# A change to a kernel

A Trainium2 kernel in Tile. Each change is traced through the code before it is run; then its result is given, and at the end why.

## The inputs

The reference program's inputs, by name, type and shape:

~~~text
r_token_idx: int32 [16384, 32]
r_mh1_idx: int32 [16384, 20]
r_mh2_idx: int32 [16384, 20]
r_mh3_idx: int32 [16384, 20]
r_oh1_idx: int32 [16384]
r_oh2_idx: int32 [16384]
r_oh3_idx: int32 [16384]
r_oh4_idx: int32 [16384]
L0_rec_word_emb: float32 [50000, 300]
L0_rec_emb_mh1: float32 [1000, 64]
L0_rec_emb_mh2: float32 [5000, 64]
L0_rec_emb_mh3: float32 [10000, 64]
L0_rec_emb_oh1: float32 [100, 64]
L0_rec_emb_oh2: float32 [50, 64]
L0_rec_emb_oh3: float32 [20, 64]
L0_rec_emb_oh4: float32 [1000, 64]
L0_rec_wide_mh1: float32 [1000, 1]
L0_rec_wide_mh2: float32 [5000, 1]
L0_rec_wide_mh3: float32 [10000, 1]
L0_rec_wide_oh1: float32 [100, 1]
L0_rec_wide_oh2: float32 [50, 1]
L0_rec_wide_oh3: float32 [20, 1]
L0_rec_wide_oh4: float32 [1000, 1]
L0_rec_W1: float32 [748, 1024]
L0_rec_b1: float32 [1024]
L0_rec_W2: float32 [1024, 512]
L0_rec_b2: float32 [512]
L0_rec_W3: float32 [512, 256]
L0_rec_b3: float32 [256]
L0_rec_Wd: float32 [256, 1]
L0_rec_bd: float32 [1]
~~~

## The kernel

This version passes the check below.

~~~python
from contextlib import ExitStack
import concourse.bass as bass
import concourse.tile as tile
from concourse import mybir
from concourse.masks import make_identity
from concourse._compat import with_exitstack
F32 = mybir.dt.float32
BF16 = mybir.dt.bfloat16
FP8 = mybir.dt.float8e3
I32 = mybir.dt.int32
U32 = mybir.dt.uint32
U16 = mybir.dt.uint16
U8 = mybir.dt.uint8
SIZES = {F32: 4, I32: 4, U32: 4, BF16: 2, U16: 2, FP8: 1, U8: 1}
AF = mybir.ActivationFunctionType
ALU = mybir.AluOpType
AX = mybir.AxisListType
P = 128
N_TOK, TOK_D = 32, 300
N_MH, EMB = 20, 64
ROW = EMB + 1
D1, D2, D3 = 1024, 512, 256
TOK_GROUP = 2
TOK_LAG = 3
TOK_BUFS = 6
HOT_BUFS = 2
LANES = 8
WAKE = 27
EARLY = 3
BLOCK = 256
LAYER_TILES = 3
TWOS, ONES = 12, 8
SLOTS = 2 * LAYER_TILES
FRONT_STEPS = 24
FRONT_PACE = 2.0
TILE_STEPS = 10.4
TILE_STEPS_SUMS = 8.5
TILE_STEPS_LAST = 9.0
STORE_LAG = 2
HALF = P // 2
UPPER = 256.0
COUNT = 64.0
N_SMALL = 3 * N_MH + 4
ONEHOT = 6
SPLIT = 7
PART = 3 * SPLIT
STEPS = -(-HALF // ONEHOT)
TABLE_PACE = 1.5
LAYER_TIME = 2.5
SMALL = ("e1", "o4", "e2", "e3", "o1", "o2", "o3")
WIDE_IN_FRONT = ("mh1", "mh3", "oh2", "oh4")
COLUMN = {f: k * ROW for k, f in enumerate(("e1", "e2", "e3", "o1", "o2", "o3", "o4"))}
TOK_AT = 7 * ROW
WIDE_AT = COLUMN["o4"]
G_COLS = TOK_AT + TOK_D
IDX_MH = N_TOK
IDX_COLS = N_TOK + N_SMALL
class Instruction:
    __slots__ = ("emit", "sequencer", "stream", "tick", "waits", "known", "signals", "value", "batch")
    def __init__(self, emit, sequencer, stream):
        self.emit, self.sequencer, self.stream = emit, sequencer, stream
        self.signals = False
        self.batch = [self]
    def knows(self, stream):
        return self.tick if stream == self.stream else self.known.get(stream, 0)
class Queue:
    def __init__(self, program, name, engine):
        self.program, self.name, self.engine = program, name, engine
    def __getattr__(self, method):
        def record(*args, **operands):
            aps = [x for x in args if isinstance(x, bass.AP)]
            named = {k: x for k, x in operands.items() if isinstance(x, bass.AP)}
            outs = [named.pop("out")] if "out" in named else [aps.pop(0)]
            call = getattr(self.engine, method)
            return self.program.record(
                lambda: call(*args, **operands), self.name, self.name, aps + list(named.values()), outs
            )
        return record
class Program:
    def __init__(self, tc):
        self.tc, self.nc = tc, tc.nc
        self.engines = {
            "PE": self.nc.tensor,
            "DVE": self.nc.vector,
            "ACT": self.nc.scalar,
            "POOL": self.nc.gpsimd,
            "SP": self.nc.sync,
        }
        self.tensor, self.vector, self.scalar, self.gpsimd = (
            Queue(self, name, self.engines[name]) for name in ("PE", "DVE", "ACT", "POOL")
        )
        self.streams, self.in_order, self.ticks, self.members = {}, [], [], []
        for name in ("PE", "DVE", "ACT", "POOL"):
            self.stream(name, True)
        self.known = {name: {} for name in self.engines}
        self.accesses, self.program = {}, []
        self.lanes = 0
        self.taken = {}
    def stream(self, name, in_order=False):
        if name not in self.streams:
            self.streams[name] = len(self.in_order)
            self.in_order.append(in_order)
            self.ticks.append(0)
            self.members.append([])
        return self.streams[name]
    @staticmethod
    def region(ap):
        size = SIZES[ap.dtype]
        pitch = size_of(ap.tensor)
        at = int(ap.offset) * size
        p0, b0 = divmod(at, pitch)
        dims = [(int(step), int(n)) for step, n in ap.ap]
        span = sum((n - 1) * abs(step) for step, n in dims[1:])
        return p0, p0 + dims[0][1], b0, b0 + (span + 1) * size
    def record(self, emit, sequencer, stream, reads, writes, clear=(), batch=None):
        ins = Instruction(emit, sequencer, self.stream(stream))
        if batch is not None:
            batch.append(ins)
            ins.batch = batch
        needed = {}
        def need(other):
            other = other.batch[-1]
            if other.batch is ins.batch:
                return
            if other.stream == ins.stream and stream == "PE":
                return
            best = needed.get(other.stream)
            if best is None or best.tick < other.tick:
                needed[other.stream] = other
        regions = [(self.region(ap), ap.tensor.name, False) for ap in reads if on_chip(ap)]
        regions += [(self.region(ap), ap.tensor.name, True) for ap in writes if on_chip(ap)]
        for (p0, p1, b0, b1), name, write in regions:
            for (q0, q1, c0, c1, wrote, _), other in self.accesses.get(name, {}).items():
                if (write or wrote) and p0 < q1 and q0 < p1 and b0 < c1 and c0 < b1:
                    need(other)
            if name in self.taken and not write and sequencer != "PE":
                banks, bank = self.taken.pop(name)
                banks.free.append(bank)
        for other in clear:
            need(other)
        known = self.known[sequencer]
        waits = [o for s, o in needed.items() if known.get(s, 0) < o.tick]
        waits = [
            o
            for o in waits
            if not any(d is not o and d.knows(o.stream) >= o.tick for d in waits)
        ]
        if waits:
            known = dict(known)
            for o in waits:
                for s, tick in o.known.items():
                    if known.get(s, 0) < tick:
                        known[s] = tick
                known[o.stream] = max(known.get(o.stream, 0), o.tick)
                o.signals = True
            self.known[sequencer] = known
        ins.waits = waits
        self.ticks[ins.stream] += 1
        ins.tick = self.ticks[ins.stream]
        ins.known = known
        self.members[ins.stream].append(ins)
        for region, name, write in regions:
            p0, p1, b0, b1 = region
            held = self.accesses.setdefault(name, {})
            if write:
                for key in [
                    k for k in held if p0 <= k[0] and k[1] <= p1 and b0 <= k[2] and k[3] <= b1
                ]:
                    if held[key] is not ins:
                        del held[key]
        for region, name, write in regions:
            self.accesses[name][(*region, write, ins.stream)] = ins
        self.program.append(ins)
        return ins
    def dma(self, queue, lane=None, **operands):
        name = "SP" if queue is self.nc.sync else "ACT"
        clear = ()
        if lane is None:
            lane = f"lane{self.lanes % LANES}"
            self.lanes += 1
            before = self.members[self.stream(lane)]
            clear = before[-1:]
        out, in_ = operands["out"], operands["in_"]
        return self.record(lambda: queue.dma_start(**operands), name, lane, [in_], [out], clear)
    def gather(self, lane, out, table, index, batch, buffer):
        def emit():
            return self.nc.gpsimd.indirect_dma_start(
                out=out,
                out_offset=None,
                in_=table,
                in_offset=bass.IndirectOffsetOnAxis(ap=index, axis=0),
            )
        return self.record(emit, "POOL", lane, [index], [out if batch else buffer], batch=batch)
    def emit(self, last):
        semaphores = {}
        counts = [0] * len(self.in_order)
        def semaphore(s):
            if s not in semaphores:
                name = next(n for n, k in self.streams.items() if k == s)
                semaphores[s] = self.tc.alloc_semaphore(f"sem_{name}")
            return semaphores[s]
        for s, ordered in enumerate(self.in_order):
            if any(not ordered or i.signals for i in self.members[s]):
                semaphore(s)
        def wait(engine, waits):
            for k in range(0, len(waits), 2):
                ins = engine.wait_ge(semaphore(waits[k].stream), waits[k].value)
                for o in waits[k + 1 : k + 2]:
                    ins.wait_op(semaphore(o.stream), o.value, "sem-ge")
        with self.tc.tile_critical():
            for ins in self.program:
                engine, waits = self.engines[ins.sequencer], ins.waits
                wait(engine, waits[1:])
                made = ins.emit()
                for o in waits[:1]:
                    made.wait_op(semaphore(o.stream), o.value, "sem-ge")
                s = ins.stream
                if not self.in_order[s]:
                    counts[s] += 16
                    made.then_inc(semaphore(s), 16)
                elif ins.signals:
                    counts[s] += 1
                    made.then_inc(semaphore(s), 1)
                ins.value = counts[s]
                assert counts[s] < 32768
            wait(self.engines["SP"], last)
def size_of(tensor):
    n = 1
    for d in list(tensor.shape)[1:]:
        n *= int(d)
    return n * SIZES[tensor.dtype]
def on_chip(ap):
    return ap.space in (bass.MemoryType.SB, bass.MemoryType.PSUM)
class Banks:
    def __init__(self, program, pool, shape, name, bufs):
        self.program = program
        self.free = [
            pool.tile(shape, F32, name=f"{name}{k}", tag=f"{name}{k}") for k in range(bufs)
        ]
    def next(self):
        if not self.free:
            self.flush()
        bank = self.free.pop(0)
        self.program.taken[bank.tensor.name] = (self, bank)
        return bank
class Ring:
    def __init__(self, pool, shape, dtype, name, bufs):
        self.all = [
            pool.tile(shape, dtype, name=f"{name}{k}", tag=f"{name}{k}") for k in range(bufs)
        ]
        self.used = 0
    def next(self):
        self.used += 1
        return self.all[(self.used - 1) % len(self.all)]
    @property
    def slot(self):
        return (self.used - 1) % len(self.all)
@with_exitstack
def kernel_body(
    ctx: ExitStack,
    tc: tile.TileContext,
    idx: bass.AP,
    word: bass.AP,
    mh1: bass.AP,
    mh2: bass.AP,
    mh3: bass.AP,
    oh1: bass.AP,
    oh2: bass.AP,
    oh3: bass.AP,
    oh4: bass.AP,
    w1: bass.AP,
    b1: bass.AP,
    w2: bass.AP,
    b2: bass.AP,
    w3: bass.AP,
    b3: bass.AP,
    wd: bass.AP,
    bd: bass.AP,
    out: bass.AP,
):
    nc = tc.nc
    B = out.shape[0]
    NSUB, N = BLOCK // P, LAYER_TILES * P
    M1, M2, M3 = D1 // P, D2 // P, D3 // P
    NK = 6
    tables = {"e1": mh1, "o4": oh4, "e2": mh2, "e3": mh3, "o1": oh1, "o2": oh2, "o3": oh3}
    slices, n_h = {}, 0
    for f in SMALL:
        n = -(-tables[f].shape[0] // P)
        slices[f] = (n_h, n_h + n)
        n_h += n
    program = Program(tc)
    core, nc = nc, program
    pool = ctx.enter_context(tc.tile_pool(name="sbuf", bufs=1))
    psum = ctx.enter_context(tc.tile_pool(name="psum", bufs=1, space=bass.MemoryType.PSUM))
    def tile_of(shape, dtype, name):
        return pool.tile(shape, dtype, name=name, tag=name)
    tokp = Ring(pool, [P, TOK_GROUP * TOK_D], F32, "tok_rows", TOK_BUFS)
    idxp = Ring(pool, [P, NSUB, N_TOK], I32, "it", 4)
    ix_tile = tile_of([P, 2, N_SMALL], I32, "ix")
    low_tile = tile_of([P, max(2 * N_SMALL, n_h)], I32, "low")
    keys_tile = tile_of([P, max(4 * N_SMALL, n_h)], BF16, "keys")
    scp = Ring(pool, [P, P, 2, 2], BF16, "sc", 2)
    ohp = Ring(pool, [P, 2 * ONEHOT, n_h], BF16, "hot", HOT_BUFS)
    cp = Ring(pool, [P, n_h, HALF], U16, "cnt", 2)
    gp = Ring(pool, [P, G_COLS], F32, "g", 3)
    wp = Ring(pool, [P, 1], F32, "wide", 2)
    x_ring = tile_of([P, SLOTS, NK, P], F32, "x")
    shared = {
        "even": tile_of([P, max(M2 * N, PART * ROW)], F32, "even"),
        "odd": tile_of([P, max(M1 * N, PART * ROW)], F32, "odd"),
    }
    ps_h = Banks(program, psum, [P, 512], "ph", 2)
    ps_c = Banks(program, psum, [P, 2, 512], "pc", 2)
    pg_tile = psum.tile([P, 512], F32, name="pg", tag="pg")
    own = psum.tile([P, 512], F32, name="own", tag="own")
    chunk_rows = [
        [(0, 300, 428)],
        [(0, 428, 556)],
        [(0, 556, 684)],
        [(1, 684, 748), (1 + EMB, 0, TOK_D - 2 * P)],
        [(0, TOK_D - 2 * P, TOK_D - P)],
        [(0, TOK_D - P, TOK_D)],
    ]
    chunk_k = [max(at + b - a for at, a, b in rows) for rows in chunk_rows]
    chunk_at = [1, 1 + 2 * ROW, 1 + 4 * ROW, WIDE_AT, G_COLS - 2 * P, G_COLS - P]
    N_EARLY = 3
    def sync_dma(**operands):
        return program.dma(core.sync, **operands)
    ident = tile_of([P, P], F32, "ident")
    make_identity(nc, ident)
    ident_bf = tile_of([P, P], BF16, "ident_bf")
    nc.vector.tensor_copy(ident_bf, ident)
    scale = tile_of([P, NK], F32, "scale")
    nc.vector.memset(scale, 1.0)
    nc.vector.memset(scale[:, 0:1], 1.0 / N_MH)
    nc.vector.memset(scale[0:EMB, 1:2], 1.0 / N_MH)
    nc.vector.memset(scale[:, 4:6], 1.0 / N_TOK)
    nc.vector.tensor_reduce(scale[:, 3:4], ident[:, 0 : 1 + EMB], AX.X, ALU.add)
    nc.vector.tensor_scalar(
        scale[:, 3:4], scale[:, 3:4], 1.0 - 1.0 / N_TOK, 1.0 / N_TOK, op0=ALU.mult, op1=ALU.add
    )
    tok_sum = own[:, 128 : 128 + TOK_D]
    iota_i = low_tile[:, 0:n_h]
    nc.gpsimd.iota(iota_i, pattern=[[1, n_h]], base=0, channel_multiplier=0)
    iota_s = keys_tile[:, 0:n_h]
    nc.vector.tensor_copy(iota_s, iota_i)
    nc.vector.tensor_copy(own[:, 0 : n_h // 2], iota_s.bitcast(F32))
    iota = own[:, 0 : n_h // 2].bitcast(BF16)
    first = tile_of([P, 1, N_SMALL], I32, "first")
    lookups = [("e1", N_MH), ("e2", N_MH), ("e3", N_MH), ("o1", 1), ("o2", 1), ("o3", 1), ("o4", 1)]
    at = 0
    for f, n in lookups:
        nc.vector.memset(first[:, :, at : at + n], slices[f][0])
        at += n
    terms = tile_of([P, n_h, 3 * ROW], BF16, "terms")
    early_use = gp.all[-1]
    minus_count = early_use[:, 0 : P // 2].bitcast(BF16)
    nc.vector.tensor_single_scalar(minus_count, ident, -1.0 / COUNT, op=ALU.mult)
    zeros = early_use[:, P // 2 : P // 2 + ROW]
    nc.vector.memset(zeros, 0.0)
    def load_tables(part0, tag):
        raw = shared[tag][:, 0 : PART * ROW].rearrange("p (h d) -> p h d", d=ROW)
        for f in SMALL:
            table, (h0, h1) = tables[f], slices[f]
            full, rest = divmod(table.shape[0], P)
            a, b = max(h0, part0), min(h0 + full, part0 + PART)
            if a < b:
                sync_dma(
                    out=raw[:, a - part0 : b - part0, :],
                    in_=table[(a - h0) * P : (b - h0) * P, :].rearrange("(h p) d -> p h d", p=P),
                )
            if rest and part0 <= h0 + full < part0 + PART:
                sync_dma(out=raw[rest:P, h0 + full - part0, :], in_=zeros[rest:P, :])
                sync_dma(out=raw[0:rest, h0 + full - part0, :], in_=table[full * P :, :])
        return raw
    def convert_tables():
        tags = ("even", "odd")
        parts = range(0, n_h, PART)
        raws = [load_tables(parts[k], tags[k]) for k in range(2)]
        yield
        pieces = []
        for k, part0 in enumerate(parts):
            for at in range(part0, min(part0 + PART, n_h), SPLIT):
                pieces.append((k, at, min(at + SPLIT, part0 + PART, n_h)))
        def term(p, c):
            _, a, b = pieces[p]
            return terms[:, a:b, c * ROW : (c + 1) * ROW]
        def rows(p):
            k, a, b = pieces[p]
            return raws[k][:, a - parts[k] : b - parts[k], :]
        def make(p, c):
            if c == 0:
                nc.scalar.activation(term(p, 0), rows(p), AF.Copy, scale=COUNT)
                return
            _, a, b = pieces[p]
            left = ps_h.next()[:, 0 : (b - a) * ROW].rearrange("p (h d) -> p h d", d=ROW)
            nc.tensor.matmul(left, ident, rows(p), start=True, stop=False)
            for k in range(c):
                nc.tensor.matmul(left, minus_count, term(p, k), start=False, stop=(k == c - 1))
            nc.scalar.activation(term(p, c), left, AF.Copy, scale=COUNT)
        for step in range(len(pieces) + 2):
            for c in (2, 1, 0):
                if 0 <= step - c < len(pieces):
                    make(step - c, c)
            k, _, b = pieces[min(max(step - 2, 0), len(pieces) - 1)]
            if step >= 2 and b in parts and k + 2 < len(parts):
                raws.append(load_tables(parts[k + 2], tags[k % 2]))
            yield 1
    w1_sb = tile_of([P, NK, D1], F32, "w1_sb")
    w2_sb = tile_of([P, M1, D2], F32, "w2_sb")
    w3_sb = tile_of([P, M2, D3], F32, "w3_sb")
    wd_sb = tile_of([P, M3], F32, "wd_sb")
    b1_sb = tile_of([P, M1], F32, "b1_sb")
    b2_sb = tile_of([P, M2], F32, "b2_sb")
    b3_sb = tile_of([P, M3], F32, "b3_sb")
    bd_sb = tile_of([1, 1], F32, "bd_sb")
    def load_weights():
        nc.vector.memset(w1_sb[0:1, 3, :], 0.0)
        for k, rows in enumerate(chunk_rows):
            for at, a, b in rows:
                sync_dma(out=w1_sb[at : at + b - a, k, :], in_=w1[a:b, :])
        sync_dma(out=w2_sb, in_=w2.rearrange("(k p) m -> p k m", p=P))
        sync_dma(out=w3_sb, in_=w3.rearrange("(k p) m -> p k m", p=P))
        for sb, dram in ((wd_sb, wd), (b1_sb, b1), (b2_sb, b2), (b3_sb, b3), (bd_sb, bd)):
            sync_dma(out=sb, in_=dram)
    g_of = {}
    def features(t):
        if t not in g_of:
            g_of[t] = gp.next()
        return g_of[t]
    tiles_all = B // P
    n_groups = N_TOK // TOK_GROUP
    n_all = B // P * n_groups + TOK_LAG
    summed = set()
    token_indices = {}
    def add_up(t, q, rows):
        a, b = rows
        if q == 0:
            nc.vector.tensor_add(tok_sum, a, b)
        else:
            nc.vector.tensor_add(tok_sum, tok_sum, a)
            to = tok_sum
            if q == n_groups - 1:
                to = features(t)[:, TOK_AT:G_COLS]
                summed.add(t)
            nc.vector.tensor_add(to, tok_sum, b)
    def tokens():
        under_way = []
        for n in range(n_all):
            if n < n_all - TOK_LAG:
                t, q = divmod(n, n_groups)
                it = token_indices[t // NSUB][:, t % NSUB, :].bitcast(U32)
                tok_rows, batch = tokp.next(), []
                rows = []
                for r in range(TOK_GROUP):
                    j = q * TOK_GROUP + r
                    rows.append(tok_rows[:, r * TOK_D : (r + 1) * TOK_D])
                    program.gather(f"gather{tokp.slot}", rows[-1], word, it[:, j : j + 1], batch, tok_rows)
                under_way.append((t, q, rows))
            if n >= TOK_LAG:
                add_up(*under_way.pop(0))
            yield 1
    def load_indices(blk):
        b0 = blk * BLOCK
        it = idxp.next()
        sync_dma(
            out=it, in_=idx[b0 : b0 + BLOCK, 0:N_TOK].rearrange("(s p) c -> p s c", p=P)
        )
        ix = ix_tile
        sync_dma(
            out=ix, in_=idx[b0 : b0 + BLOCK, IDX_MH:IDX_COLS].rearrange("(p f) c -> p f c", f=2)
        )
        token_indices[blk] = it
        return ix
    def lookup_keys(ix):
        low = low_tile[:, 0 : 2 * N_SMALL].rearrange("p (w c) -> p w c", w=2)
        nc.vector.tensor_single_scalar(low, ix, P - 1, op=ALU.bitwise_and)
        nc.vector.tensor_single_scalar(ix, ix, 7, op=ALU.logical_shift_right)
        keys = keys_tile[:, 0 : 4 * N_SMALL].rearrange("p (w c) -> p w c", w=2)
        view = keys.rearrange("p w (f c) -> p w f c", f=2)
        nc.vector.tensor_copy(view[:, 0], low)
        nc.vector.tensor_add(view[:, 1], ix, first.to_broadcast([P, 2, N_SMALL]))
        return keys
    def key_columns(keys):
        two = ps_c.next()
        pk = two[:, 0, 0:P].bitcast(BF16).rearrange("p (w c) -> p w c", w=2)
        for w in range(2):
            nc.tensor.transpose(pk[:, w, :], keys[:, w, :], ident_bf)
        sc = scp.next()
        def evict():
            nc.vector.tensor_copy(
                sc.rearrange("p c w d -> p w c d"), pk.unsqueeze(3).to_broadcast([P, 2, P, 2])
            )
        return sc, evict
    def one_hots(sc, s, i):
        b = i * ONEHOT
        rows = min(ONEHOT, HALF - b)
        hot = ohp.next()
        shape = [P, 2 * rows, n_h // 2, 2]
        at = s * HALF + b
        nc.vector.tensor_tensor(
            hot[:, 0 : 2 * rows, :].rearrange("p i (n d) -> p i n d", d=2),
            iota.rearrange("p (n d) -> p n d", d=2).unsqueeze(1).to_broadcast(shape),
            sc[:, at : at + rows].rearrange("p b w d -> p (b w) d").unsqueeze(2).to_broadcast(shape),
            ALU.is_equal,
        )
        upper = hot.rearrange("p (k w) n -> p k w n", w=2)[HALF:P, 0:rows, 0, 0:P]
        nc.scalar.activation(upper, upper, AF.Copy, scale=UPPER)
        return hot
    def counts(cnt, hot, i):
        b = i * ONEHOT
        rows = min(ONEHOT, HALF - b)
        n = rows // 2
        pc = ps_c.next()
        for k in range(rows):
            at = k % n * n_h
            nc.tensor.matmul(
                pc[:, k // n, at : at + n_h], hot[:, 2 * k, 0:P], hot[:, 2 * k + 1, :], start=True, stop=True
            )
        nc.scalar.activation(
            cnt[:, :, b : b + rows].rearrange("l h (g k) -> l h g k", g=2),
            pc[:, :, 0 : n * n_h].rearrange("l g (k h) -> l h g k", h=n_h),
            AF.Copy,
        )
    def field_columns(g, pair):
        a, b = COLUMN[pair[0]], COLUMN[pair[-1]]
        by_field = g[:, 0:TOK_AT].rearrange("p (f d) -> p f d", d=ROW)
        return by_field[:, a // ROW : b // ROW + 1 : max((b - a) // ROW, 1)]
    def small_sums(t, cnt):
        by_slice = cnt.bitcast(FP8)
        for i in (0, 2, 4, 6):
            pair = SMALL[i : i + 2]
            n = len(pair)
            pg = pg_tile[:, 0 : 2 * 3 * ROW].rearrange("p (f d) -> p f d", f=2)
            def evict(pair=pair, n=n, pg=pg):
                nc.vector.tensor_reduce(
                    field_columns(features(t), pair),
                    pg[:, 0:n, :].rearrange("p f (c d) -> p f d c", c=3),
                    AX.X,
                    ALU.add,
                )
            for j, f in enumerate(pair):
                h0, h1 = slices[f]
                for h in range(h0, h1):
                    nc.tensor.matmul(
                        pg[:, j, :], by_slice[:, h, :], terms[:, h, :], start=(h == h0), stop=(h == h1 - 1)
                    )
                    yield evict if f == pair[-1] and h == h1 - 1 else None
    def wide_term(g):
        wide = wp.next()
        nc.vector.tensor_reduce(
            wide,
            g[:, 2 * ROW - 1 : 8 * ROW - 1].rearrange("p (c d) -> p c d", d=2 * ROW)[:, :, 0:2],
            AX.XY,
            ALU.add,
        )
        nc.vector.tensor_add(g[:, WIDE_AT : WIDE_AT + 1], wide, g[:, 0:1])
    class Block:
        def __init__(self, first, n):
            self.first, self.n, self.missing = first, n * P, NK * n
            at = first % SLOTS
            self.x = x_ring[:, at : at + n]
        def transpose(self, t, ks):
            at = t - self.first
            g = features(t)
            n = 3
            banks = len(ks) // n
            if banks > 1:
                two = ps_c.next()
            else:
                two = ps_h.next()[:, 0 : n * P].unsqueeze(1)
            pt = two[:, :, 0 : n * P].rearrange("p a (c b) -> p a c b", c=n)
            for j, k in enumerate(ks):
                c = chunk_at[k]
                nc.tensor.transpose(pt[:, j // n, j % n, :], g[:, c : c + P], ident)
            self.missing -= len(ks)
            def evict():
                nc.vector.tensor_tensor(
                    self.x[:, at, ks[0] : ks[-1] + 1, :].rearrange("p (a c) b -> p a c b", a=banks),
                    pt,
                    scale[:, ks[0] : ks[-1] + 1]
                    .rearrange("p (a c) -> p a c", a=banks)
                    .unsqueeze(3)
                    .to_broadcast([P, banks, n, P]),
                    ALU.mult,
                )
            return evict
        def chunk(self, k):
            return self.x[: chunk_k[k], :, k, :]
        def wide(self):
            return self.x[0:1, :, 3, :]
    def early_part(block):
        part = []
        for pair in range(2):
            two = ps_c.next()
            part += [two[:, 0, :], two[:, 1, :]]
        part.append(pg_tile)
        for m, to in enumerate(part):
            for k in range(N_EARLY):
                nc.tensor.matmul(
                    to[:, 0 : block.n],
                    w1_sb[: chunk_k[k], k, m * P : (m + 1) * P],
                    block.chunk(k)[:, 0],
                    start=(k == 0),
                    stop=False,
                )
        return part
    pending, rows_out, stores = [], [], []
    def flush_rows():
        while rows_out:
            rows_out.pop(0)()
    def flush_stores(all_of_them=False):
        for entry in list(stores):
            entry[0] -= 1
            if all_of_them or entry[0] < 0:
                stores.remove(entry)
                entry[1]()
    def flush_outputs():
        while pending:
            pending.pop(0)()
    ps_h.flush = flush_outputs
    def N_of(src):
        return src.shape[-1] * (src.shape[1] if len(src.shape) == 3 else 1)
    def layer(dst, weights, bias, srcs, n_out, part=None):
        n = N_of(srcs[0])
        for m in range(n_out):
            if rows_out:
                if m:
                    flush_rows()
                else:
                    flush_outputs()
            begun = part is not None and m < len(part)
            ph = part[m] if begun else ps_h.next()
            for k, src in enumerate(srcs):
                if begun and k < N_EARLY:
                    continue
                if k == len(srcs) - 1:
                    flush_outputs()
                to = ph[:, 0:n]
                if len(src.shape) == 3:
                    to = to.rearrange("p (a b) -> p a b", b=P)
                nc.tensor.matmul(
                    to,
                    weights[: src.shape[0], k, m * P : (m + 1) * P],
                    src,
                    start=(k == 0),
                    stop=(k == len(srcs) - 1),
                )
                if k < len(srcs) - 1:
                    yield 1
            def evict(m=m, ph=ph):
                nc.scalar.activation(dst()[:, m, 0:n], ph[:, 0:n], AF.Relu, bias=bias[:, m : m + 1])
            pending.append(evict)
            yield 1
    def mlp(block, part=None):
        n = block.n
        hidden = {}
        def h(name, m, tag):
            def get():
                if name not in hidden:
                    hidden[name] = shared[tag][:, 0 : m * N].rearrange("p (m n) -> p m n", m=m)
                return hidden[name]
            return get
        h1, h2, h3 = h("h1", M1, "odd"), h("h2", M2, "even"), h("h3", M3, "odd")
        yield from layer(h1, w1_sb, b1_sb, [block.chunk(k) for k in range(NK)], M1, part)
        yield from layer(h2, w2_sb, b2_sb, [h1()[:, k, 0:n] for k in range(M1)], M2)
        flush_outputs()
        yield from layer(h3, w3_sb, b3_sb, [h2()[:, k, 0:n] for k in range(M2)], M3)
        def finish():
            po = ps_h.next()
            po = po[0:1, 0:n].rearrange("o (a b) -> o a b", b=P)
            y = block.wide()
            nc.tensor.matmul(po, ident[0:1, 0:1], y, start=True, stop=False)
            for k in range(M3):
                nc.tensor.matmul(
                    po,
                    wd_sb[:, k : k + 1],
                    h3()[:, k, 0:n].rearrange("p (a b) -> p a b", b=P),
                    start=False,
                    stop=(k == M3 - 1),
                )
            nc.scalar.activation(y, po, AF.Sigmoid, bias=bd_sb)
            b0 = block.first * P
            def store():
                sync_dma(out=out[b0 : b0 + n, :].rearrange("(a b) o -> o a b", b=P), in_=y)
            stores.append([STORE_LAG, store])
        rows_out.append(finish)
    class Paced:
        def __init__(self, gen, size=1):
            self.gen, self.size, self.done = gen, size, 0
        def to(self, size):
            while self.done < size:
                work = next(self.gen, self)
                if work is self:
                    return
                self.done += (work or 0) * self.size
        def finish(self):
            for _ in self.gen:
                pass
    n_of = {f: slices[f][1] - slices[f][0] for f in SMALL}
    sizes_of_pairs = [sum(n_of[f] for f in SMALL[i : i + 2]) for i in (0, 2, 4, 6)]
    large = -(-sizes_of_pairs[1] // 6)
    early_sums = {1: sizes_of_pairs[0], 9: sizes_of_pairs[2], **{i: large for i in range(3, 7)}}
    early_sums[7] = sizes_of_pairs[1] - 5 * large
    late_sums = {2: large, 10: sizes_of_pairs[3]}
    sums_done = [0]
    for i in range(STEPS):
        sums_done.append(min(sums_done[-1] + early_sums.get(i, 0) + late_sums.get(i, 0), n_h))
    later = []
    def run_sums(gen, n, step, due):
        for _ in range(n):
            evict = next(gen, None)
            if evict:
                later.append((due, evict))
    def flush(step):
        for entry in [e for e in later if e[0] <= step]:
            later.remove(entry)
            entry[1]()
    tiles = B // P
    n_steps = tiles * STEPS + WAKE
    mlp_work = NK * M1 + M1 * M2 + M2 * M3
    sizes = [LAYER_TILES] * ((tiles - 2 * TWOS - ONES) // LAYER_TILES) + [2] * TWOS + [1] * ONES
    ends = [n for k, size in enumerate(sizes) for n in [sum(sizes[: k + 1])] * size]
    block_of = {}
    front = FRONT_STEPS * FRONT_PACE
    pace = (n_all - front) / (n_steps - FRONT_STEPS)
    def tokens_by(step):
        return min(FRONT_PACE * step, front + pace * (step - FRONT_STEPS))
    def speed(step):
        left = n_steps - step
        return 1 / (TILE_STEPS if left > WAKE else TILE_STEPS_SUMS if left > STEPS + EARLY else TILE_STEPS_LAST)
    def start(block):
        layers = Paced(mlp(block), LAYER_TIME * block.n / P)
        layers.total = mlp_work * layers.size
        return layers
    def block_for(t):
        if t not in block_of:
            n = ends[t] - t
            block = Block(t, n)
            block_of.update({t + k: block for k in range(n)})
        return block_of[t]
    ix = load_indices(0)
    toks = Paced(tokens())
    tables_on_chip = convert_tables()
    next(tables_on_chip)
    tables_on_chip = Paced(tables_on_chip)
    sc, evict = key_columns(lookup_keys(ix))
    evict()
    hot = one_hots(sc, 0, 0)
    layers, cnt, sums, waiting, complete = None, None, None, [], []
    for step in range(n_steps):
        t, i = divmod(step, STEPS)
        s = t % NSUB
        blk = t // NSUB + 1
        more = blk * NSUB < tiles
        if i == 0:
            sums = small_sums(t - 1, cnt) if 1 <= t <= tiles else None
            if t < tiles:
                if s == 0 and t:
                    sc = next_sc
                cnt = cp.next()
        if t < tiles:
            hot_now = hot
            if more and s == 0 and i == 0:
                ix = load_indices(blk)
            if more and s == 0 and i == 8:
                next_keys = lookup_keys(ix)
            if i < STEPS - 1:
                hot = one_hots(sc, s, i + 1)
            elif t + 1 < tiles:
                hot = one_hots(next_sc if s == NSUB - 1 else sc, (s + 1) % NSUB, 0)
            flush_outputs()
            counts(cnt, hot_now, i)
            tables_on_chip.to(TABLE_PACE * (step - 2))
            if t == 1 and i == STEPS - 1:
                load_weights()
        else:
            flush_outputs()
        if sums:
            run_sums(sums, early_sums.get(i, 0), step, step)
        outputs = list(rows_out)
        if waiting and step >= waiting[0][0]:
            _, k, ks = waiting[0]
            if k in summed or ks[0] < N_EARLY and k == tiles - 1:
                waiting.pop(0)
                block = block_for(k)
                later.append((step, block.transpose(k, ks)))
                if not block.missing:
                    complete.append(block)
                    completed = step
        if complete and layers is None and step > completed:
            layers, target = start(complete.pop(0)), 0
        toks.to(tokens_by(step + 1))
        if t < tiles and more and s == 1 and i == (5 if t > 1 else 9):
            next_sc, evict = key_columns(next_keys)
            later.append((step, evict))
        ahead = 0
        if sums:
            ahead = n_h * (i + 1) / STEPS - sums_done[i + 1]
        if layers:
            target += mlp_work * LAYER_TIME * speed(step)
            layers.to(target + ahead)
            if layers.done >= layers.total:
                layers.finish()
                target -= layers.total
                layers = start(complete.pop(0)) if complete else None
        if sums:
            run_sums(sums, late_sums.get(i, 0), step, step + 1)
        flush(step)
        if outputs and rows_out[: len(outputs)] == outputs:
            flush_rows()
        flush_stores()
        if i == 0 and 2 <= t <= tiles + 1:
            wide_term(features(t - 2))
            if t - 2 < tiles - 1:
                waiting.append((step + 2, t - 2, range(NK)))
            else:
                waiting.append((step + 1, t - 2, range(N_EARLY)))
                waiting.append((step + 2, t - 2, range(N_EARLY, NK)))
        if step == n_steps - EARLY:
            part = early_part(block_of[tiles - 1])
    while complete or layers:
        if layers:
            layers.finish()
        layers = Paced(mlp(complete.pop(0))) if complete else None
    flush_outputs()
    flush_rows()
    for _, k, ks in waiting:
        block = block_for(k)
        block.transpose(k, ks)()
    Paced(mlp(block, part)).finish()
    flush_outputs()
    flush_rows()
    flush_stores(True)
    program.emit([program.members[program.stream(f"lane{k}")][-1] for k in range(LANES)])
def kernel(**inputs):
    import numpy as np
    import concourse.bacc as bacc
    from concourse.bass_utils import run_bass_kernel_spmd
    a = {k: np.asarray(v) for k, v in inputs.items()}
    def w(name):
        return a["L0_rec_" + name]
    batch = a["r_token_idx"].shape[0]
    indices = [a["r_token_idx"], a["r_mh1_idx"], a["r_mh2_idx"], a["r_mh3_idx"]]
    indices += [a[f"r_oh{i}_idx"][:, None] for i in (1, 2, 3, 4)]
    laid = {"idx": np.concatenate(indices, axis=1), "word_emb": w("word_emb")}
    for t in ("mh1", "mh2", "mh3", "oh1", "oh2", "oh3", "oh4"):
        row = [w("emb_" + t), w("wide_" + t)]
        laid[t] = np.concatenate(row[::-1] if t in WIDE_IN_FRONT else row, axis=1)
    for i in (1, 2, 3):
        laid[f"W{i}"] = w(f"W{i}")
        laid[f"b{i}"] = w(f"b{i}").reshape(-1, P).T
    laid["Wd"] = w("Wd").reshape(-1, P).T
    laid["bd"] = w("bd").reshape(1, 1)
    nc = bacc.Bacc("TRN2", target_bir_lowering=False, num_devices=1)
    arrays, args = {}, []
    for name, x in laid.items():
        x = np.ascontiguousarray(x)
        arrays[f"in_{name}_dram"] = x
        args.append(
            nc.dram_tensor(
                f"in_{name}_dram", x.shape, mybir.dt.from_np(x.dtype), kind="ExternalInput"
            ).ap()
        )
    args.append(nc.dram_tensor("out_0_dram", (batch, 1), F32, kind="ExternalOutput").ap())
    with tile.TileContext(nc) as tc:
        kernel_body(tc, *args)
    r = run_bass_kernel_spmd(nc, [arrays], core_ids=[0])
    return r.results[0]["out_0_dram"]
~~~

## The check

Each version is built for the chip and then run in the instruction-level simulator with its race detector on. The run must end, and the outputs must be finite and agree with the reference within bounds. A version can fail by a data race, a semaphore race, a deadlock, NaN or inf, wrong values, a read of memory that it has not written, or a refusal by the build. The simulator fills memory that was never written with NaN and refuses most reads of bytes that still belong to an earlier tile. Tile gives a tile its slot at its first write; tiles of one tag take their slots in the order in which the code first writes them, while other ready work may be reordered; a deadlock over slots is found when the kernel is built.

## Change 1, to the kernel above

~~~diff
--- before.py
+++ after.py
@@ -22,7 +22,7 @@
 D1, D2, D3 = 1024, 512, 256
 TOK_GROUP = 2
 TOK_LAG = 3
-TOK_BUFS = 6
+SUMS = 4
 HOT_BUFS = 2
 LANES = 8
 WAKE = 27
@@ -182,15 +182,17 @@
             clear = before[-1:]
         out, in_ = operands["out"], operands["in_"]
         return self.record(lambda: queue.dma_start(**operands), name, lane, [in_], [out], clear)
-    def gather(self, lane, out, table, index, batch, buffer):
+    def gather(self, lane, out, table, index, add):
         def emit():
+            how = dict(compute_op=ALU.add) if add else {}
             return self.nc.gpsimd.indirect_dma_start(
                 out=out,
                 out_offset=None,
                 in_=table,
                 in_offset=bass.IndirectOffsetOnAxis(ap=index, axis=0),
+                **how,
             )
-        return self.record(emit, "POOL", lane, [index], [out if batch else buffer], batch=batch)
+        return self.record(emit, "POOL", lane, [index], [out])
     def emit(self, last):
         semaphores = {}
         counts = [0] * len(self.in_order)
@@ -295,7 +297,7 @@
     psum = ctx.enter_context(tc.tile_pool(name="psum", bufs=1, space=bass.MemoryType.PSUM))
     def tile_of(shape, dtype, name):
         return pool.tile(shape, dtype, name=name, tag=name)
-    tokp = Ring(pool, [P, TOK_GROUP * TOK_D], F32, "tok_rows", TOK_BUFS)
+    tok_sums = [tile_of([P, SUMS, TOK_D], F32, f"tok_sums{k}") for k in range(2)]
     idxp = Ring(pool, [P, NSUB, N_TOK], I32, "it", 4)
     ix_tile = tile_of([P, 2, N_SMALL], I32, "ix")
     low_tile = tile_of([P, max(2 * N_SMALL, n_h)], I32, "low")
@@ -340,7 +342,6 @@
     nc.vector.tensor_scalar(
         scale[:, 3:4], scale[:, 3:4], 1.0 - 1.0 / N_TOK, 1.0 / N_TOK, op0=ALU.mult, op1=ALU.add
     )
-    tok_sum = own[:, 128 : 128 + TOK_D]
     iota_i = low_tile[:, 0:n_h]
     nc.gpsimd.iota(iota_i, pattern=[[1, n_h]], base=0, channel_multiplier=0)
     iota_s = keys_tile[:, 0:n_h]
@@ -434,32 +435,27 @@
     n_all = B // P * n_groups + TOK_LAG
     summed = set()
     token_indices = {}
-    def add_up(t, q, rows):
-        a, b = rows
-        if q == 0:
-            nc.vector.tensor_add(tok_sum, a, b)
-        else:
-            nc.vector.tensor_add(tok_sum, tok_sum, a)
-            to = tok_sum
+    def add_up(t):
+        nc.vector.tensor_reduce(
+            features(t)[:, TOK_AT:G_COLS],
+            tok_sums[t % 2].rearrange("p k d -> p d k"),
+            AX.X,
+            ALU.add,
+        )
+        summed.add(t)
+    def tokens():
+        for n in range(n_all):
+            t, q = divmod(n, n_groups)
+            if n < n_all - TOK_LAG:
+                it = token_indices[t // NSUB][:, t % NSUB, :].bitcast(U32)
+                for j in range(q * TOK_GROUP, (q + 1) * TOK_GROUP):
+                    k = j % SUMS
+                    program.gather(
+                        f"sum{t % 2 * SUMS + k}", tok_sums[t % 2][:, k, :], word, it[:, j : j + 1], j >= SUMS
+                    )
+            t, q = divmod(n - TOK_LAG, n_groups)
             if q == n_groups - 1:
-                to = features(t)[:, TOK_AT:G_COLS]
-                summed.add(t)
-            nc.vector.tensor_add(to, tok_sum, b)
-    def tokens():
-        under_way = []
-        for n in range(n_all):
-            if n < n_all - TOK_LAG:
-                t, q = divmod(n, n_groups)
-                it = token_indices[t // NSUB][:, t % NSUB, :].bitcast(U32)
-                tok_rows, batch = tokp.next(), []
-                rows = []
-                for r in range(TOK_GROUP):
-                    j = q * TOK_GROUP + r
-                    rows.append(tok_rows[:, r * TOK_D : (r + 1) * TOK_D])
-                    program.gather(f"gather{tokp.slot}", rows[-1], word, it[:, j : j + 1], batch, tok_rows)
-                under_way.append((t, q, rows))
-            if n >= TOK_LAG:
-                add_up(*under_way.pop(0))
+                add_up(t)
             yield 1
     def load_indices(blk):
         b0 = blk * BLOCK
~~~

### Trace

1. Hunks in order.
 a. `TOK_BUFS = 6` becomes `SUMS = 4`.
 b. `gather` takes `add`, passes `compute_op=ALU.add` when set, has no batch, and records a write of `[out]`.
 c. The ring `tok_rows` (6 buffers of 600 fp32) becomes `tok_sums0` and `tok_sums1`, each `[P, 4, 300]` fp32.
 d. `tok_sum = own[:, 128:428]` in PSUM is removed.
 e. `add_up(t)` is one `tensor_reduce`. `tokens` gathers into slot `k = j % SUMS` on stream `sum{t % 2 * SUMS + k}` and calls `add_up` when `divmod(n - TOK_LAG, n_groups)` gives `q == n_groups - 1`.

2. Space and names. The old ring held 6 * 600 * 4 = 14400 bytes per partition and the new tiles hold 2 * 1200 * 4 = 9600. SBUF use shrinks. The replaced lines hold the uses of `tokp`, `rows` and `tok_sum`. `own` still carries the iota in its first columns. No space refusal arises.

3. Gather chain for t = 0. n = 0 gives j = 0, 1 and n = 1 gives j = 2, 3, all with `j >= SUMS` false, so these are plain writes to slots 0 to 3. n = 2 gives j = 4, 5 with add true on slots 0 and 1. Does the accumulate wait for the earlier write? The Trainium skill, in DMA: Bandwidth & Descriptors, warns that an accumulating DMA reads its destination and writes it later, and must wait for the earlier DMA's semaphore. Slot k covers bytes 1200k to 1200k + 1200. `record` finds the earlier write there, and `need` skips only the same instruction's batch or a PE stream. Each gather has its own batch, so the wait is kept, for example `sum0 >= 16` for j = 4. j = 8 waits for 32. The last, j = 28, waits for 112 and brings the lane to 128.

4. Can different increments meet one wait? Each lane has one gather in flight: an add waits for its predecessor. The first plain gather of tile t + 2 waits for the reduce of tile t, which itself waited for all four lanes. The key of the reduce's read covers the whole tile, so a slot write does not delete it. For t = 2, j = 0, both the DVE read and the gather write in slot 0 are needed; the former `knows` the latter, so one wait suffices transitively. Full multiples of 16 are awaited. Each lane reaches 64 * tiles in total, against about 85 * tiles for the old lanes, so the 32768 assertion is no nearer.

5. Legality of the accumulate. It is issued from POOL, where the same page places per-element accumulate. The dtype is fp32 on both sides, each partition is named once in the destination, and 300 elements lie under the 2048 CCE limit. Whether the builder accepts the keyword is not shown in the printed lines.

6. The reduce operands. The input is `"p k d -> p d k"`, shape [128, 300, 4], steps 1 and 300 within a 1200-element row. The output is [128, 300] at `TOK_AT:G_COLS`. `region` gives span 299 + 900, so bytes 0 to 4800, the whole tile. All is fp32 in SBUF. The operands are legal and dependencies cover every slot.

7. Last trip. The final tile's q = 15 comes at n = n_all - TOK_LAG - 1, and its reduce at n = n_all - 1, where n - 3 is the last group index. No tile is missed at the end. In a middle trip, n = 18 gives n - 3 = 15, hence (0, 15), so `add_up(0)` runs after all 16 groups of tile 0 were recorded. Tile 1 has then issued into `tok_sums1` only, so the parity split holds.

8. First trips. The old code guarded with `if n >= TOK_LAG`; that guard is gone. What does `divmod(n - TOK_LAG, n_groups)` give below 3? n = 0 gives divmod(-3, 16) = (-1, 13). n = 1 gives (-1, 14). n = 2 gives divmod(-1, 16) = (-1, 15). The test `q == n_groups - 1` is 15 == 15, true. So `add_up(-1)` is called.

9. Following that call. `features(-1)` is absent from `g_of`, so it takes `gp.next()`, buffer g0. The source is `tok_sums[-1 % 2]`, and -1 % 2 is 1 in Python, so `tok_sums1`. Who has written it? The gathers so far are j = 0 to 5 of t = 0, all into `tok_sums0`. The first write of `tok_sums1` is at n = 16. No memset of it stands anywhere in the printed code. `toks.to(tokens_by(step + 1))` reaches 2 at step 0 and 4 at step 1, so n = 2 runs in step 1. The `tensor_reduce` reads 4800 bytes per partition that nothing has written, and it has no wait on any writer. This is certain on every schedule: the later gathers into `tok_sums1` are even made to wait for this read.

10. Does the NaN reach an output? It lands in g0 columns 455 to 754. The ring shifts by one: tile 0 takes g1, tile 1 takes g2 and tile 2 takes g0. Tile 2's own `add_up` overwrites those columns before `k in summed` releases its transposes. So the stray value is overwritten rather than carried to the output; the fault is the read itself.

11. Side effect of the shift. g2 is `early_use`, holding `minus_count` and `zeros` in columns 0 to 128. Tile 1's token sum writes from column 455, at n = 34, about step 16, outside them. Its small sums write the low columns only from step 22. Table conversion has advanced by 1.5 per step since step 2, and recorded readers are tracked. With `n_h` not worked out here, this remains secondary.

12. Weighing. The accumulate chain, the semaphores and the space close. The stray `add_up(-1)` does not: it reads the never-written `tok_sums1` on every run, early in the program, before any value comparison. The check names such a read as a failure. Since the memory is NaN-filled, the report could instead name NaN on the way, but the read of unwritten memory is the forecast first failure.

Verdict before the run: it reads memory that it has not written, or goes out of bounds (chance of passing: 4 in 100).

### Result

The version read memory that it had not written, or went out of bounds.

~~~text
RuntimeError: Attempt to read data for sbuf tensor tok_sums1_62 (id: 7) accessed memory that's uninitialized
~~~

## Trying a fix

Steps 8 and 9 found it: `tok_sums1` in the message is the source of `add_up(-1)`, called at n = 2; the 62 and id 7 are likely labels of the tool. The repair must restore the lower bound `n >= TOK_LAG` before the reduce.

~~~diff
--- before.py
+++ after.py
@@ -455,5 +455,5 @@
                     )
             t, q = divmod(n - TOK_LAG, n_groups)
-            if q == n_groups - 1:
+            if n >= TOK_LAG and q == n_groups - 1:
                 add_up(t)
             yield 1
~~~

The first reduce now comes at n = 18, for tile 0, after all its gathers, and tile 1's at n = 34. The buffer order of `gp` also returns to that of the passing kernel. Each accumulate waits for its predecessor on the slot, and each refill waits for the reduce. What remains is how the simulator treats an accumulating gather, which the first fault may have hidden, and the changed order of summation; both seem small risks. Chance of passing: 87 in 100.

The patched version passed the check.

The pass confirms that `n >= TOK_LAG` cures the fault: the premature call is gone, and the reduce of each real tile is kept. It adds no wait and gives up neither overlap nor any part of the change. It bears out, in the simulator only, the accumulate chains and the new order of summation that the forecast held as risks; the patched version was not run on a chip. The code shows no second place with this slip.

## Why change 1 failed

The deciding rule, that never-written memory may as a rule not be read, comes from the check and the message. Before the change, `if n >= TOK_LAG:` held these lines back: no adding ran until three groups of gathers had been recorded, and the rows added were popped from `under_way`, which held only recorded gathers, so they always had a writer to wait on. The test on `q` alone bounds nothing from below.

On a chip (not run) the code points to no harm. The stray result goes to `features(-1)[:, TOK_AT:G_COLS]`, the first `g` buffer, which tile 2 takes. Tile 2's own `add_up` overwrites those columns before `k in summed` releases its transposes, and `record` orders the two writes. The resulting shift puts tile 1 into `early_use`, but its low columns are written from step 23 on. Three counts of `n_h` must fit a 512-column bank, so `n_h` is at most 170 and table conversion ends by step 20. Only the checker objects.

The trace in hindsight. The forecast before the run was right. Step 8 decided it, by running n = 0, 1 and 2 through `divmod`; step 9 followed the call to the unwritten tile. Two counts in step 11 are one step early, both without harm. It has the small sums of tile 1 write the low columns "only from step 22": step 22 only makes the generator, `early_sums` has no entry for i = 0, and the first write comes in step 23. It also has "at n = 34, about step 16". At step 16 the target is 2 * 17 = 34, which ends after n = 33, so n = 34 runs in step 17. Step 11 also left the early use of the third `g` buffer open on `n_h`; the 512-column bank bounds it. Step 5 left open whether the builder accepts `compute_op`: the program reached the simulator and the patched version passed, so it does. That pass also bears out, for the simulator only, the accumulate chains of steps 3 and 4.

To carry over. When a change to a lagged loop replaces a guard such as `n >= TOK_LAG` by a test on `divmod(n - TOK_LAG, ...)`, run the trips below the lag by hand: a negative quotient with the last remainder passes the test and picks a buffer by parity.
